# A change to a kernel

A Trainium2 kernel in raw Bass. Each change is traced through the code before it is run; then its result is given, and at the end why.

## The inputs

From the reference program:

~~~python
kernel_name = 'mk_perceiver_d2_seqx_r4_09e98b'
~~~

The reference program's inputs, by name, type and shape:

~~~text
x: float32 [8, 64, 256]
ctx_1024: float32 [8, 1024, 256]
fside_Bx16xSxS2_0: float32 [8, 16, 64, 1024]
L0_xattn_Wq: float32 [256, 256]
L0_xattn_Wk: float32 [256, 256]
L0_xattn_Wv: float32 [256, 256]
L0_xattn_Wo: float32 [256, 256]
L0_xattn_W1: float32 [1024, 256]
L0_xattn_b1: float32 [1024]
L0_xattn_W2: float32 [256, 1024]
L0_xattn_b2: float32 [256]
L0_xattn_g1: float32 [256]
L0_xattn_be1: float32 [256]
L0_xattn_g2: float32 [256]
L0_xattn_be2: float32 [256]
L0_attn_Ww: float32 [256, 256]
L0_attn_Wr: float32 [256, 256]
L0_attn_decay: float32 [4]
L0_attn_log_alpha: float32 [4]
L0_ffn_Wg: float32 [8, 256, 1024]
L0_ffn_Wu: float32 [8, 256, 1024]
L0_ffn_Wd: float32 [8, 1024, 256]
L1_xattn_Wq: float32 [256, 1024]
L1_xattn_Wkv: float32 [256, 2048]
L1_xattn_Wout: float32 [1024, 256]
L1_xattn_bout: float32 [256]
L1_attn_W_qkv: float32 [768, 256]
L1_attn_W_proj: float32 [256, 256]
L1_attn_b_proj: float32 [256]
L1_attn_ln_gamma: float32 [256]
L1_attn_ln_beta: float32 [256]
L1_attn_spatial_centers: float32 [256, 2]
L1_ffn_Wr: float32 [8, 256]
L1_ffn_br: float32 [8]
L1_ffn_W1: float32 [8, 1024, 256]
L1_ffn_b1: float32 [8, 1024]
L1_ffn_W2: float32 [8, 256, 1024]
L1_ffn_b2: float32 [8, 256]
~~~

## The kernel

This version passes the check below. Parts that the changes do not touch are left out, as marked.

~~~python
import numpy as np
import concourse.bass as bass
from concourse import mybir
from concourse.alu_op_type import AluOpType as ALU
F32 = mybir.dt.float32
F32R = mybir.dt.float32r
ACT = mybir.ActivationFunctionType
AX = mybir.AxisListType
P = 128
B, S, D = 8, 64, 256
TOK = B * S
NT = TOK // P
KC = D // P
KEYS = 1024
KT = KEYS // P
H, DK = 16, 16
FF, FC = 1024, 8
# ... lines 18 to 20 left out
MH, MD = 4, 64
# ... lines 22 to 27 left out
def const_layout():
# ... lines 29 to 57 left out
    at, where, cols = 0, {}, []
# ... lines 59 to 67 left out
TILES = [("T", 6, 1), ("T", 6, 0), ("K", 2), ("K", 3), ("T", 7, 1), ("T", 7, 0), ("T", 0, 1), ("T", 0, 0),
# ... lines 69 to 78 left out
class Chain:
    def __init__(self, eng, sem):
        self.eng, self.sem, self.base, self.n = eng, sem, 0, 0
    def add(self, ins):
# ... lines 83 to 86 left out
    def step(self, ins):
        self.add(ins)
        self.sync()
    def enter(self, i, per):
        self.before, self.per = self.base + self.n, per
# ... lines 92 to 95 left out
def perceiver(nc, A, out):
    sems = {}
    def sem(name):
        if name not in sems:
            sems[name] = nc.alloc_semaphore(name)
        return sems[name]
# ... lines 102 to 104 left out
    x_tok = sb("x_tok", NT, D)
    xn_tok = sb("xn_tok", NT, D)
    y_tok = sb("y_tok", NT, D)
    tmp_tok = sb("tmp_tok", NT, D)
    xnT = sb("xnT", KC, TOK)
    aT = sb("aT", KC, TOK)
# ... lines 111 to 118 left out
    PS = nc.alloc_psum_tensor("PS", [P, 8, 512], F32)
    def C(name):
        a, b = CONST_AT[name]
        return consts[:, a:b]
    class Carve:
        def __init__(self, at=0):
# ... lines 125 to 143 left out
    def bank(n, k=1):
        return PS[:, n:n + k, :].rearrange("p a b -> p (a b)")
    def bcast(ap, axis, shape):
        return ap.unsqueeze(axis).to_broadcast([ap.shape[0], *shape])
# ... lines 148 to 160 left out
    ca.at = after_w
# ... lines 162 to 180 left out
    MT, IT, T, TT, CT, X = (cb(MH, NT, P) for _ in range(6))
    vb, vnew = cb(NT, D), cb(NT, D)
    rkT, wkT = cb(KC, TOK), cb(KC, B, S)
    ssq, rinvB = cb(NT * MH), cb(NT * MH)
    cc = Carve(cb.at)
    CW = 6 * P
    stage = [cc(FC, CW) for _ in range(2)]
    cc = Carve(0)
    w_h, w_l = carve_r(cc, "w_h", 4, CW), carve_r(cc, "w_l", 4, CW)
    h_h, h_l = carve_r(cc, "h_h", 4, TOK), carve_r(cc, "h_l", 4, TOK)
    sg, hm = cc(2, TOK), cc(2, TOK)
    assert cc.at <= cb.at
    cd = Carve()
    U = cd(KC, XH, TOK)
    wv1, wo1 = cd(KC, FF), cd(FC, D)
    after_wo1 = cd.at
    wq1, wkT1 = cd(KC, FF), cd(FC, D)
    hT_flat = hT[:].rearrange("p a b -> p (a b)")
    ctxT1 = [cd(KC, KEYS), hT_flat[:, 0:KC * KEYS].rearrange("p (k n) -> p k n", k=KC)]
    ctxG = [cd(GRP, D), hT_flat[:, KC * KEYS:].rearrange("p (g n) -> p g n", g=GRP)]
    Ub = cd(KC, GRP, P)
    after_ub = cd.at
    Ub0 = [Ub[:, 0], tmp_tok[:].rearrange("p a b -> p (a b)").rearrange("p (g n) -> p g n", g=GRP)]
    Z, PTx = cd(2, 4, P), cd(2, 4, P)
# ... lines 205 to 220 stand in the diff
    wf1 = [wblk[:, j, 0:KC * FF].rearrange("p (k n) -> p k n", k=KC) for j in range(3)]
    wf2 = [wblk[:, j, KC * FF:KC * FF + FC * D].rearrange("p (k n) -> p k n", k=FC) for j in range(3)]
    bf1 = [wblk[:, j, KC * FF + FC * D:] for j in range(3)]
    wrt, b2f = cf(KC, NEXP), cf(D)
    logit, eq8, oh8 = cf(NT, NEXP), cf(NT, NEXP), cf(NT, NEXP)
    top = cf(NT)
    ohT8 = cf(TOK)
    over, blocks8 = cf(NEXP, NT), cf(NEXP)
    ends3, ends, starts3, starts = cf(NEXP, NEXP), cf(NEXP), cf(NEXP, NEXP), cf(NEXP)
    ended, owner, owner_row = cf(NB, NEXP), cf(NB), cf(NB)
# ... lines 231 to 233 left out
    placeT = cf(TOK)
    xg = cf(KC, P)
    hb = cf(FC, P)
    xn_h, xn_l = carve_r(cf, "xn_h", NT, D), carve_r(cf, "xn_l", NT, D)
    pick = carve_r(cf, "pick", 3, NT, P)
    pickT = carve_r(cf, "pickT", 3, TOK)
    yb_h, yb_l = carve_r(cf, "yb_h", D), carve_r(cf, "yb_l", D)
    rows = nc.alloc_sbuf_tensor_at("rows", [P, NB], mybir.dt.int32, offset=arena_base + 4 * cf.at)
    cf(NB)
    def ln_stats(dve, ch, src, tiles):
        for t in tiles:
            ch.add(dve.bn_stats(stats[:, t, :], src[:, t, :]))
    def ln_dve(dve, ch, k, src, dst, signal=None):
# ... lines 247 to 262 left out
    def tr_pe(pe, k, src, b0=0):
        for t in range(NT):
            pe.wait_ge(sem("tr_src"), NT * (k - 1) + t + 1)
            for kc in range(KC):
                last = pe.transpose(PS[:, b0 + kc, t * P:(t + 1) * P],
                                    src[:, t, kc * P:(kc + 1) * P], C("ident"))
                if t == NT - 1:
                    last.then_inc(sem("tr_ps"), 1)
    def tr_dve(dve, k, dst, b0=0, affine=None):
        dve.wait_ge(sem("tr_ps"), 2 * k - 1)
        if affine:
            dve.tensor_scalar(dst[:, 0], bank(b0), cols[:, 0:1], cols[:, 2:3], ALU.mult,
                              ALU.add).then_inc(sem("tr_sb"), 1)
        else:
            dve.tensor_copy(dst[:, 0], bank(b0)).then_inc(sem("tr_sb"), 1)
    def tr_act(act, k, dst, b0=0, affine=None):
        act.wait_ge(sem("tr_ps"), 2 * k)
        if affine:
            act.activation(dst[:, 1], bank(b0 + 1), ACT.Identity, scale=cols[:, 1:2],
                           bias=cols[:, 3:4]).then_inc(sem("tr_sb"), 1)
        else:
            act.copy(dst[:, 1], bank(b0 + 1)).then_inc(sem("tr_sb"), 1)
    def split_act(act, k, b0=0):
        act.wait_ge(sem("tr_ps"), 2 * k)
        for kc in range(KC):
            act.copy(xnT_h[:, kc], bank(b0 + kc)).then_inc(sem("tr_h"), 1)
    def split_dve(dve, n, b0=0):
        for kc in range(KC):
            dve.wait_ge(sem("tr_h"), 2 * n + kc - 1)
# ... lines 292 to 297 left out
    def tok_mm(pe, lhsT, rhs, b0, s, n=D):
        kk = lhsT.shape[1]
        for t in range(NT):
            for k in range(kk):
                last = pe.matmul(PS[:, b0 + t // 2, (t % 2) * D:(t % 2) * D + n],
                                 lhsT[:, k, t * P:(t + 1) * P], rhs[:, k, 0:n],
                                 start=k == 0, stop=k == kk - 1)
            if t % 2:
                last.then_inc(s, 1)
    def two(ap, i):
        return ap[:, 2 * i:2 * i + 2, :].rearrange("p a b -> p (a b)")
# ... lines 309 to 314 left out
    with nc.Block() as block:
        @block.sync
        def _(sp):
            sp.dma_start(x_tok[:], A["x"].rearrange("(t p) d -> p t d", p=P)).then_inc(sem("in_x"), 16)
            sp.dma_start(consts[:], A["consts"]).then_inc(sem("in_const"), 16)
            def w_in(dst, src, s):
                sp.dma_start(dst, src.rearrange("(k p) n -> p k n", p=P)).then_inc(sem(s), 16)
# ... lines 322 to 324 left out
            def context_in(b, first=False):
                if not first:
                    sp.wait_ge(sem("a_cl"), b * 2)
# ... lines 328 to 330 left out
            def bias_in(b, u, first=False):
                if not first:
                    sp.wait_ge(sem("a_tps0"), b * 8 + u - 7)
# ... lines 334 to 349 left out
            sp.wait_ge(sem("a_wkv"), 1)
            w_in(wo0, A["wo0"], "in_wo0")
            sp.wait_ge(sem("a_ot"), 2 * B + 1)
# ... lines 353 to 356 left out
            sp.wait_ge(sem("a2_o"), 2)
            with sp.Fori(0, NEXP // 2) as i:
                for e2 in range(2):
                    sp.wait_ge(sem("c_wl"), i * 16 + 8 * e2 + 8)
                    settle(sp)
                    sp.dma_start(stage[e2], A["wall"][bass.ds(i * 2 + e2, 1)].rearrange("a p c n -> p (a c) n"))\
                      .then_inc(sem(f"c_w{e2}"), 16)
            sp.wait_ge(sem("c_dn"), 4 + 8 * NEXP)
            w_in(wq1, A["wq1"], "in_wq1")
            w_in(wkT1, A["wkT1"], "in_wk1")
            w_in(wv1, A["wv1"], "in_wvo1")
            w_in(wo1, A["wo1"], "in_wvo1")
            with sp.Fori(0, B // 2) as i:
                for j in range(2):
                    b = i * 2 + j
                    sp.wait_ge(sem("d_sim"), b * 2 + 1)
                    settle(sp)
                    sp.dma_start(ctxT1[j], A["ctxT"][bass.ds(b, 1)].rearrange("a (k p) n -> p (a k) n", p=P))\
                      .then_inc(sem(f"d_ctxT{j}"), 16)
                    sp.wait_ge(sem("d_w"), b * 4 + 1)
# ... lines 377 to 383 stand in the diff
            w_in(wrt, A["wrt"], "in_wrt")
            sp.dma_start(b2f[0:NEXP], A["b2f"]).then_inc(sem("in_wrt"), 16)
            sp.wait_ge(sem("x_tok"), 6)
            sp.dma_start(out.rearrange("(t p) d -> p t d", p=P), x_tok[:]).then_inc(sem("stored"), 16)
            sp.wait_ge(sem("stored"), 16)
        @block.gpsimd
        def _(pool):
            def context(b, i, first=False):
                pool.wait_ge(sem("a_ctx_in"), b * 16 + 16)
                if not first:
                    pool.wait_ge(sem("a_vps"), b * 4 - 4)
                    settle(pool)
                for ki in range(KC):
                    pool.tensor_copy(ctx_h[i][:, ki], ctxT0[:, ki]).then_inc(sem("a_ch"), 1)
                context_low(b, i)
            def context_low(b, i):
                for ki in range(KC):
                    pool.wait_ge(sem("a_ch"), b * 2 + ki + 1)
                    pool.tensor_tensor(ctx_l[i][:, ki], ctxT0[:, ki], wide(ctx_h[i][:, ki]), ALU.subtract)\
                        .then_inc(sem("a_cl"), 1)
            def queries(b, i):
                for part, z in ((q_h, qz_h), (q_l, qz_l)):
                    pool.tensor_tensor(z[i][:], bcast(wide(part[:, :, bass.ds(b * S, S)]), 2, (KC, 2, S)),
                                       bcast(bcast(C("half2"), 1, (KC, 2)), 3, (KC, 2, S)), ALU.mult)\
# ... lines 408 to 422 left out
            pool.wait_ge(sem("d_ue0"), 2 * FC)
            def grouped(i, j):
                b = i * 2 + j
                pool.wait_ge(sem("d_sim"), b * 2 + 1)
                settle(pool)
                pool.tensor_copy(Ub0[j].rearrange("p g (h i) -> p g h i", i=GI),
                                 U[:, 0, :, bass.ds(b * S, S)].rearrange("p h (g i) -> p g h i", i=GI))\
                    .then_inc(sem("d_ub0"), 1)
            pool.wait_ge(sem("d_ub0"), 1)
            grouped(0, 1)
            with pool.Fori(1, B // 2) as i:
# ... lines 434 to 441 stand in the diff
                        pool.wait_ge(sem("e_y"), 1)
                    else:
                        pool.wait_ge(sem("e_yown"), 4 * i + n)
                    pool.tensor_tensor(pair(y_tok, i), pair(y_tok, i), vec(v), ALU.mult if n == 0 else ALU.add)\
                        .then_inc(sem("e_yown"), 1)
                pool.wait_ge(sem("e_yown"), 4 * i + 3)
                pool.tensor_tensor(pair(x_tok, i), pair(x_tok, i), pair(y_tok, i), ALU.add)\
                    .then_inc(sem("e_yown"), 1)
            pool.wait_ge(sem("f_rows"), 1)
            for k in range(NB):
                if k >= 3:
                    pool.wait_ge(sem("f_dn"), k - 2)
                pool.indirect_dma_start(wblk[:, k % 3, :], None, A["wf"],
                                        bass.IndirectOffsetOnAxis(ap=rows[:, k:k + 1], axis=0))\
                    .then_inc(sem(f"f_w{k % 3}"), 16)
        @block.tensor
        def _(pe):
# ... lines 459 to 463 left out
            tr_pe(pe, 1, xn_tok)
            pe.wait_ge(sem("in_wq0"), 16)
            pe.wait_ge(sem("tr_sb"), 2)
# ... lines 467 to 471 left out
            def tile_free(b, *tile, first=False, last_batch=False, tail=False):
                at, early = TILES.index(tile), False
                while True:
                    at -= 3
                    if at < 0:
                        if early:
                            return
                        at, early = at + len(TILES), True
# ... lines 480 to 510 left out
            def scores(b, i, p):
                if p % 2 == 0:
                    pe.wait_ge(sem("a_kl"), b * 4 + p + 2)
                if p == 0:
                    pe.wait_ge(sem("a_qz"), b * 2 + 2)
                pe.wait_ge(sem("a_z"), b * 8 + 2 * p + 2)
                kc = p // 2
                for half in range(2):
                    c = slice(half * 512, (half + 1) * 512)
                    for n, (q, k) in enumerate(((qz_h, kT_h), (qz_h, kT_l), (qz_l, kT_h))):
                        for j2 in range(2):
                            j = 2 * (p % 2) + j2
                            r = slice(32 * j, 32 * j + 32)
                            last = pe.matmul(bank(2 * j2 + half), q[i][r, kc].rearrange("p a b -> p (a b)"),
                                             k[r, kc, c], start=n == 0, stop=n == 2)
                            if half and n == 2:
                                last.then_inc(sem("a_s"), 1)
# ... lines 528 to 536 left out
            def weighted(b, kc):
                if kc == 0:
                    pe.wait_ge(sem("a_vev"), b * 4 + 4)
                for g in range(2):
                    pe.wait_ge(sem(f"a_tev{g}"), b * 8 + 4 * kc + 4)
                pe.wait_ge(sem("a_ot"), b * 2 + kc + 1)
                for kt in range(KT):
                    for j in range(4):
                        pe.matmul(PS[32 * j:32 * j + 32, 7, 0:P],
                                  v0[:, kt, kc * P + 32 * j:kc * P + 32 * j + 32],
                                  pT[:, j, kt, :], start=kt == 0, stop=kt == KT - 1)
                pe.wait_ge(sem("a_rl"), b * 2 + kc + 1)
                for j in range(4):
                    last = pe.matmul(PS[32 * j:32 * j + 32, 7, P:P + S], rdiag[:, j, :], C("pick64"),
                                     start=True, stop=True)
                last.then_inc(sem("a_pv"), 1)
# ... lines 553 to 605 left out
            tok_mm(pe, aT, wo0, 0, sem("a2_o"))
            tr_pe(pe, 2, tmp_tok, 4)
            pe.wait_ge(sem("in_w12"), 32)
            pe.wait_ge(sem("tr_sb"), 4)
# ... lines 610 to 617 left out
            tok_mm(pe, hT, w2_0, 4, sem("a2_y"))
            tr_pe(pe, 3, xn_tok)
            pe.wait_ge(sem("in_wwr"), 32)
            pe.wait_ge(sem("tr_sb"), 6)
            tok_mm(pe, xnT, ww, 2, sem("b_v"))
            tr_pe(pe, 4, tmp_tok, 4)
            pe.wait_ge(sem("tr_sb"), 8)
# ... lines 625 to 671 left out
            pe.wait_ge(sem("tr_sb"), 10)
            tok_mm(pe, aT, wr, 2, sem("b_out"))
            tr_pe(pe, 6, xn_tok)
            pe.wait_ge(sem("tr_l"), 2)
            def down(i, s, start=False, stop=False):
                pe.wait_ge(sem("c_hl"), i * 16 + s + 1)
                for t in range(NT):
                    tk = slice(t * P, (t + 1) * P)
# ... lines 680 to 702 left out
            pe.wait_ge(sem("tr_sb"), 12)
# ... lines 704 to 713 left out
            for c in range(FC):
# ... lines 715 to 717 left out
                for dc in range(KC):
                    for h2 in range(2):
                        if c:
                            pe.wait_ge(sem(f"d_ue{dc}"), 2 * (c - 1) + h2 + 1)
                        r = slice(64 * h2, 64 * h2 + 64)
                        pe.matmul(bank(2 + 2 * h2 + dc), wkT1[r, c, dc * P:(dc + 1) * P], qs1[r, c % 2, :],
                                  start=True, stop=True).then_inc(sem(f"d_u{dc}"), 1)
# ... lines 725 to 738 left out
            def sums(i, j):
# ... lines 740 to 746 left out
                for hf in range(2):
                    pe.wait_ge(sem("d_te"), b * 2 + hf + 1)
                    for dc in range(KC):
                        pe.wait_ge(sem(f"d_we{dc}"), b * 2 + hf + 1)
# ... lines 751 to 767 left out
            for c in range(FC):
                if c >= 2:
                    pe.wait_ge(sem("d_oe"), c - 1)
                for ki in range(KC):
                    for h2 in range(2):
                        last = pe.matmul(PS[64 * h2:64 * h2 + 64, c % 2, :],
                                         wv1[:, ki, (2 * c + h2) * XD:(2 * c + h2 + 1) * XD],
                                         U[:, ki, 2 * c + h2, :], start=ki == 0, stop=ki == KC - 1)
                last.then_inc(sem("d_o"), 1)
            pe.wait_ge(sem("d_oe"), FC)
            tok_mm(pe, hT, wo1, 2, sem("d_out"))
# ... lines 779 to 826 stand in the diff
                    last = pe.matmul(PS[:, 2, t * NEXP:(t + 1) * NEXP], xnT[:, ki, t * P:(t + 1) * P],
                                     wrt[:, ki, :], start=ki == 0, stop=ki == KC - 1)
            last.then_inc(sem("f_log"), 1)
            pe.wait_ge(sem("f_oh8"), 1)
            counts = lambda a, b: PS[:, 4, a * NEXP:b * NEXP]
            chose = lambda a, b: oh8[:, a:b, :].rearrange("p t e -> p (t e)")
            pe.matmul(counts(0, NT + 1), zero8, C("column")[:, 0:(NT + 1) * NEXP], start=True, stop=False)
            pe.matmul(counts(0, NT), C("earlier"), chose(0, NT), start=False, stop=False)
            for back in range(1, NT + 1):
                last = pe.matmul(counts(back, NT + 1), C("ones"), chose(0, NT + 1 - back), start=False,
                                 stop=back == NT)
            last.then_inc(sem("f_count"), 1)
            for t in range(NT):
                last = pe.transpose(PS[0:NEXP, 3, t * P:(t + 1) * P], oh8[:, t, :], C("ident"))
            last.then_inc(sem("f_oht"), 1)
            def gather(k, j):
                pe.wait_ge(sem("f_pick"), k + 1)
                for kc in range(KC):
                    for t in range(NT):
                        for part in (xn_h, xn_l):
                            last = pe.matmul(PS[:, 0, kc * P:(kc + 1) * P], part[:, t, kc * P:(kc + 1) * P],
# ... lines 848 to 859 left out
            def step(i, j, first=False, last_step=False):
                k = i * 3 + j
                pe.wait_ge(sem(f"f_w{j}"), i * 16 + 16)
                pe.wait_ge(sem("f_xg"), k + 1)
                for c in range(FC):
                    for ki in range(KC):
                        last = pe.matmul(PS[:, 1 + c // 4, (c % 4) * P:(c % 4 + 1) * P],
                                         wf1[j][:, ki, c * P:(c + 1) * P], xg[:, ki, :],
                                         start=ki == 0, stop=ki == KC - 1)
                    if c % 4 == 3:
                        last.then_inc(sem("f_upd" if c // 4 else "f_upa"), 1)
                if not first:
                    scatter(k - 1, (j + 2) % 3)
                if not last_step:
                    gather(k + 1, (j + 1) % 3)
                for c in range(FC):
                    pe.wait_ge(sem("f_hd" if c // 4 else "f_ha"), k * 4 + c % 4 + 1)
                    last = pe.matmul(PS[:, 5, 0:D], hb[:, c, :], wf2[j][:, c, :], start=c == 0, stop=c == FC - 1)
                last.then_inc(sem("f_dn"), 1)
# ... lines 879 to 897 left out
        def _(act):
            act.sem_inc(sem("d_we1"), 2)
            ln_act(act, 1)
            def context(ki):
                act.wait_ge(sem("a_ctx_in"), 16)
                act.copy(ctx_h[0][:, ki], ctxT0[:, ki]).then_inc(sem("a_ch"), 1)
            tr_act(act, 1, xnT)
            act.wait_ge(sem("in_wkv0"), 32)
            act.copy(wk_h[:], wk0).then_inc(sem("a_wkvh"), 1)
            act.copy(wv_h[:], wv0).then_inc(sem("a_wkvh"), 1)
            context(0)
            context(1)
            for mo in range(KC):
                act.wait_ge(sem("a_qps"), mo + 1)
                act.mul(qT0[:, mo], bank(2 + mo), DK ** -0.5).then_inc(sem("a_qsb"), 1)
            for mo in range(KC):
                act.wait_ge(sem("a_qsb"), mo + 1)
                act.copy(q_h[:, mo], qT0[:, mo]).then_inc(sem("a_qh"), 1)
# ... lines 916 to 923 left out
            def exps(b, u):
                act.wait_ge(sem("a_z"), b * 8 + u + 3)
                act.activation(ring[:, u, :], ring[:, u, :], ACT.Exp, bias=nmax0[:, u:u + 1], scale=-1.0,
                               accum_out=rsum0[:, u:u + 1]).then_inc(sem("a_exp"), 1)
# ... lines 928 to 975 left out
            act.activation(ed, dec, ACT.Exp, scale=-1.0).then_inc(sem("b_functions"), 1)
            act.wait_ge(sem("b_arguments"), 1)
            act.activation(lg, small[:, 56:60], ACT.Ln).then_inc(sem("b_functions"), 1)
            act.activation(alpha, lal, ACT.Exp).then_inc(sem("b_functions"), 1)
# ... lines 980 to 994 left out
            for i in range(2):
                act.wait_ge(sem("b_v"), i + 1)
                act.copy(two(vb, i), bank(2 + i)).then_inc(sem("b_copied"), 1)
            act.wait_ge(sem("tr_ps"), 8)
            act.copy(rkT[:, 1], bank(5))
            act.copy(wkT[:, 1, :, 1:S], bank(5).rearrange("p (b s) -> p b s", b=B)[:, :, 0:S - 1])\
               .then_inc(sem("tr_sb"), 1)
            for h in range(MH):
                act.wait_ge(sem("b_gram"), h + 1)
                act.copy(IT[:, h].rearrange("p a b -> p (a b)"), bank(4 + h)).then_inc(sem("b_copied"), 1)
            for k in range(1, LEVELS):
                for h in range(MH):
                    act.wait_ge(sem("b_x"), 4 * (k - 1) + h + 1)
                    act.copy(X[:, h].rearrange("p a b -> p (a b)"), bank(h)).then_inc(sem("b_xsb"), 1)
            for i in range(2):
                act.wait_ge(sem("b_vn"), i + 1)
                act.copy(two(vnew, i), bank(4 + i)).then_inc(sem("b_vnsb"), 1)
            tr_act(act, 5, aT)
            ln_act(act, 5)
            def weights(i, s):
# ... lines 1015 to 1017 left out
                act.copy(w_h[:, s % 4, :], stage[s // 8 % 2][:, s % 8, :]).then_inc(sem("c_wh"), 1)
            def experts(i, last_two=False):
                for s in range(16):
# ... lines 1021 to 1026 left out
                    act.copy(h_h[:, s % 4, :], hm[:, s % 2, :]).then_inc(sem("c_hh"), 1)
# ... lines 1028 to 1035 left out
            def queries(c):
# ... lines 1037 to 1040 left out
                act.mul(qs1[:, c % 2, :], bank(c % 2), XD ** -0.5).then_inc(sem("d_qs"), 1)
            queries(0)
            for c in range(FC):
                if c + 1 < FC:
                    queries(c + 1)
                for h2 in range(2):
                    act.wait_ge(sem("d_u1"), 2 * c + h2 + 1)
                    act.copy(U[:, 1, 2 * c + h2, :], bank(3 + 2 * h2)).then_inc(sem("d_ue1"), 1)
            act.wait_ge(sem("d_ue0"), 2 * FC)
            act.copy(Ub0[0].rearrange("p g (h i) -> p g h i", i=GI),
                     U[:, 0, :, 0:S].rearrange("p h (g i) -> p g h i", i=GI)).then_inc(sem("d_ub0"), 1)
            def exps(b):
                for hf in range(2):
                    act.wait_ge(sem("d_z"), b * 2 + hf + 3)
                    for g in range(4):
                        last = act.activation(Z[:, hf, g, :], Z[:, hf, g, :], ACT.Exp, bias=mx1[:, hf, g:g + 1],
                                              scale=-1.0, accum_out=rs1[:, hf, g:g + 1])
                    last.then_inc(sem("d_e"), 1)
            def transposed(b):
                for hf in range(2):
                    act.wait_ge(sem("d_t"), b * 2 + hf + 3)
                    act.copy(PTx[:, hf].rearrange("p a b -> p (a b)"), bank(2 + hf)).then_inc(sem("d_te"), 1)
            def summed(b):
                for hf in range(2):
                    act.wait_ge(sem("d_w"), b * 4 + hf * 2 + 7)
                    act.copy(U[:, 1, :, bass.ds(b * S + hf * 32, 32)].rearrange("p h (g i) -> p g h i", g=4),
                             PS[:, 5 + 2 * hf, :].rearrange("p (g h i) -> p g h i", g=4, h=XH))\
                       .then_inc(sem("d_we1"), 1)
            exps(0)
            with act.Fori(1, B) as b:
                transposed(b - 1)
                exps(b)
                summed(b - 1)
            transposed(B - 1)
            summed(B - 1)
            for c in range(FC):
                act.wait_ge(sem("d_o"), c + 1)
                act.copy(hT[:, c, :], bank(c % 2)).then_inc(sem("d_oe"), 1)
# ... lines 1079 to 1116 stand in the diff
            act.copy(ohT8[0:NEXP], PS[0:NEXP, 3, :]).then_inc(sem("f_ohs"), 1)
            def tokens(k):
                act.wait_ge(sem("f_x"), k + 1)
                act.copy(xg.rearrange("p a b -> p (a b)"), PS[:, 0, 0:KC * P]).then_inc(sem("f_xg"), 1)
            def result(k):
                act.wait_ge(sem("f_dn"), k + 1)
                act.copy(yb_h[:], PS[:, 5, 0:D]).then_inc(sem("f_yh"), 1)
            def step(i, j, first=False, last_step=False):
                k = i * 3 + j
                if not first:
                    result(k - 1)
                act.wait_ge(sem(f"f_w{j}"), i * 16 + 16)
                act.wait_ge(sem("f_upa"), k + 1)
                for c in range(4):
                    act.activation(hb[:, c, :], PS[:, 1, c * P:(c + 1) * P], ACT.Relu, bias=bf1[j][:, c:c + 1])\
                       .then_inc(sem("f_ha"), 1)
                if not last_step:
                    tokens(k + 1)
            tokens(0)
            act.wait_ge(sem("f_place"), 1)
            act.copy(placeT, bank(4)).then_inc(sem("f_placeT"), 1)
# ... lines 1138 to 1147 left out
        def _(dve):
            ch = Chain(dve, sem("dve_own"))
# ... lines 1150 to 1159 left out
            ln_dve(dve, ch, 1, x_tok, xn_tok, sem("tr_src"))
            tr_dve(dve, 1, xnT)
            def key(b, n):
                c = slice((n % 2) * 512, (n % 2 + 1) * 512)
                dve.wait_ge(sem("a_kh"), b * 4 + n + 1)
                dve.tensor_tensor(kT_l[:, n // 2, c], bank(tile_bank("K", n)), wide(kT_h[:, n // 2, c]),
                                  ALU.subtract).then_inc(sem("a_kl"), 1)
# ... lines 1167 to 1171 left out
            def inverse(b, kc):
                dve.wait_ge(sem("a_exp"), b * 8 + 4 * kc + 4)
                ch.step(dve.reciprocal(rinv0, rsum0[:, 4 * kc:4 * kc + 4]))
                dve.tensor_tensor(rdiag, bcast(rinv0, 2, (4, 32)), bcast(C("pair32"), 1, (4, 32)),
                                  ALU.mult).then_inc(sem("a_rl"), 1)
            def outputs(b, kc):
                dve.wait_ge(sem("a_pv"), b * 2 + kc + 1)
                ch.step(dve.tensor_scalar(osel, PS[:, 7, 0:S], C("half2")[:, 0:1], None, ALU.mult))
                ch.step(dve.scalar_tensor_tensor(osel2, PS[:, 7, S:2 * S], C("half2")[:, 1:2], osel,
                                                 ALU.mult, ALU.add))
                dve.tensor_tensor(aT[:, kc, bass.ds(b * S, S)], osel2, PS[:, 7, P:P + S], ALU.mult)\
                   .then_inc(sem("a_ot"), 1)
            def scores(b, u, settled):
                dve.wait_ge(sem("a_s"), b * 8 + u + 1)
                dve.wait_ge(sem(f"a_bias_in{u}"), b * 16 + 16)
                if not settled:
                    settle(dve)
                dve.tensor_tensor_reduce(out=ring[:, u, :], in0=bank(2 * (u % 2), 2), in1=ring[:, u, :],
                                         scale=-1.0, scalar=3e38, op0=ALU.add, op1=ALU.min,
                                         accum_out=nmax0[:, u:u + 1]).then_inc(sem("a_z"), 1)
# ... lines 1192 to 1227 left out
            dve.tensor_tensor(wk_l[:], wk0, wide(wk_h[:]), ALU.subtract).then_inc(sem("a_wkv"), 1)
            dve.tensor_tensor(wv_l[:], wv0, wide(wv_h[:]), ALU.subtract).then_inc(sem("a_wkv"), 1)
            for mo in range(KC):
                dve.wait_ge(sem("a_qh"), mo + 1)
# ... lines 1232 to 1255 left out
            ln_dve(dve, ch, 2, y_tok, tmp_tok, sem("tr_src"))
# ... lines 1257 to 1284 left out
            dve.sem_inc(sem("x_tok"), 1)
            ln_stats(dve, ch, x_tok, range(NT))
            ln_dve(dve, ch, 4, x_tok, xn_tok, sem("tr_src"))
            tr_dve(dve, 3, xnT)
            heads = lambda ap: ap[:].rearrange("p t (h d) -> p (t h) d", h=MH)
            dve.wait_ge(sem("tr_src"), 3 * NT)
            ch.step(dve.tensor_tensor(tmp_tok[:], xn_tok[:], xn_tok[:], ALU.mult))
            dve.reduce_sum(ssq, heads(tmp_tok), axis=AX.X).then_inc(sem("b_arguments"), 1)
# ... lines 1293 to 1295 left out
            dve.tensor_tensor(heads(tmp_tok), heads(xn_tok), bcast(rinvB, 2, (NT * MH, MD)), ALU.mult)\
               .then_inc(sem("tr_src"), NT)
            dve.wait_ge(sem("tr_ps"), 7)
            ch.add(dve.tensor_copy(rkT[:, 0], bank(4)))
            dve.tensor_copy(wkT[:, 0, :, 1:S], bank(4).rearrange("p (b s) -> p b s", b=B)[:, :, 0:S - 1])\
               .then_inc(sem("tr_sb"), 1)
            tiles = lambda ap: bcast(ap, 1, (NT, P))
            for h in range(MH):
# ... lines 1304 to 1307 left out
                ch.add(dve.tensor_tensor(T[:, h], tiles(C("ident")), T[:, h], ALU.subtract))
                ch.step(dve.tensor_tensor(TT[:, h], MT[:, h], tiles(C("up0")), ALU.mult))
                ch.add(dve.tensor_tensor(TT[:, h], tiles(C("ident")), TT[:, h], ALU.subtract))
                dve.tensor_tensor(CT[:, h], MT[:, h], tiles(C("up1")), ALU.mult).then_inc(sem("b_ct"), 1)
            for k in range(1, LEVELS):
                for h in range(MH):
# ... lines 1314 to 1316 left out
                    if k == LEVELS - 1:
                        dve.tensor_tensor(TT[:, h], TT[:, h], new_tt, ALU.subtract).then_inc(sem("b_inv"), 1)
# ... lines 1319 to 1323 left out
            for h in range(MH):
                dve.wait_ge(sem("b_copied"), 3 + h)
                dve.tensor_tensor(IT[:, h], IT[:, h], tiles(decayed[:, h, :]), ALU.mult).then_inc(sem("b_inv"), 1)
            dve.wait_ge(sem("b_functions"), 3)
            for i in range(2):
                dve.wait_ge(sem("b_o"), i + 1)
                dve.tensor_tensor(pair(tmp_tok, i).rearrange("p t (h d) -> p t h d", h=MH),
                                  PS[:, 6 + i, :].rearrange("p (t h d) -> p t h d", t=2, h=MH),
                                  bcast(bcast(small[:, 52:56], 1, (2, MH)), 3, (2, MH, MD)), ALU.mult)\
                   .then_inc(sem("tr_src"), 2)
# ... lines 1334 to 1340 left out
            dve.sem_inc(sem("x_tok"), 1)
            ln_dve(dve, ch, 5, x_tok, xn_tok, sem("tr_src"))
            def weights(i, s):
                dve.wait_ge(sem("c_wh"), i * 16 + s + 1)
                dve.tensor_tensor(w_l[:, s % 4, :], stage[s // 8 % 2][:, s % 8, :], wide(w_h[:, s % 4, :]),
                                  ALU.subtract).then_inc(sem("c_wl"), 1)
# ... lines 1347 to 1367 left out
            dve.sem_inc(sem("x_tok"), 1)
            ln_stats(dve, ch, x_tok, range(NT))
            ln_dve(dve, ch, 6, x_tok, xn_tok, sem("tr_src"))
            tr_dve(dve, 7, xnT)
            for c in range(FC):
                for h2 in range(2):
                    dve.wait_ge(sem("d_u0"), 2 * c + h2 + 1)
                    dve.tensor_copy(U[:, 0, 2 * c + h2, :], bank(2 + 2 * h2)).then_inc(sem("d_ue0"), 1)
# ... lines 1376 to 1380 left out
            def scores(b):
                for hf in range(2):
                    dve.wait_ge(sem("d_sim"), b * 2 + hf + 4)
                    dve.wait_ge(sem("d_t"), b * 2 + hf + 1)
                    settle(dve)
                    for g in range(4):
                        last = dve.tensor_tensor_reduce(out=Z[:, hf, g, :], in0=PS[:, hf, g * P:(g + 1) * P],
                                                        in1=C("group"), scale=-1.0, scalar=3e38, op0=ALU.add,
                                                        op1=ALU.min, accum_out=mx1[:, hf, g:g + 1])
                    last.then_inc(sem("d_z"), 1)
# ... lines 1391 to 1403 left out
            dve.wait_ge(sem("d_ue1"), 2 * FC)
            grouped(0)
            scores(0)
            grouped(1)
            probabilities(0)
            with dve.Fori(1, B - 1) as b:
                ch.enter(b - 1, 2)
                scores(b)
# ... lines 1412 to 1415 left out
            scores(B - 1)
            probabilities(B - 1)
            summed(B - 2)
            summed(B - 1)
            ch.step(dve.tensor_tensor(pair(x_tok, 0), pair(x_tok, 0), vec(V_BOUT), ALU.add))
            ch.step(dve.tensor_tensor(pair(x_tok, 1), pair(x_tok, 1), vec(V_BOUT), ALU.add))
            for i in range(2):
                dve.wait_ge(sem("d_out"), i + 1)
                ch.step(dve.tensor_tensor(two(x_tok, i), bank(2 + i), two(x_tok, i), ALU.add))
                ln_stats(dve, ch, x_tok, (2 * i, 2 * i + 1))
            ch.sync()
            dve.sem_inc(sem("x_tok"), 1)
            ln_dve(dve, ch, 7, x_tok, xn_tok, sem("tr_src"))
# ... lines 1429 to 1482 stand in the diff
                                      ALU.add))
            ch.step(dve.reduce_max(top, logit, axis=AX.X))
            ch.step(dve.tensor_tensor(eq8, logit, bcast(top, 2, (NT, NEXP)), ALU.is_equal))
            ch.step(dve.tensor_tensor(eq8, eq8, bcast(C("first"), 1, (NT, NEXP)), ALU.mult))
            ch.step(dve.reduce_max(top, eq8, axis=AX.X))
            dve.tensor_tensor(oh8, eq8, bcast(top, 2, (NT, NEXP)), ALU.is_equal).then_inc(sem("f_oh8"), 1)
            dve.wait_ge(sem("f_xnh"), 1)
            dve.tensor_tensor(xn_l[:], xn_tok[:], wide(xn_h[:]), ALU.subtract).then_inc(sem("f_xnl"), 1)
            dve.wait_ge(sem("f_count"), 1)
            ch.step(dve.tensor_tensor(over, bcast(PS[:, 4, NT * NEXP:(NT + 1) * NEXP], 2, (NEXP, NT)),
                                      bcast(C("full"), 1, (NEXP, NT)), ALU.is_gt))
            ch.step(dve.reduce_sum(blocks8, over, axis=AX.X))
            square = lambda ap: ap.rearrange("p (a b) -> p a b", a=NEXP)
            ch.add(dve.tensor_tensor(ends3, bcast(blocks8, 1, (NEXP, NEXP)), square(C("upto")), ALU.mult))
            ch.step(dve.tensor_tensor(starts3, bcast(blocks8, 1, (NEXP, NEXP)), square(C("before")), ALU.mult))
            ch.add(dve.reduce_sum(ends, ends3, axis=AX.X))
            ch.step(dve.reduce_sum(starts, starts3, axis=AX.X))
            ch.step(dve.tensor_tensor(ended, bcast(ends, 1, (NB, NEXP)), bcast(C("block"), 2, (NB, NEXP)), ALU.is_le))
            ch.step(dve.reduce_sum(owner, ended, axis=AX.X))
            ch.step(dve.tensor_scalar(owner, owner, float(NEXP - 1), float(P), ALU.min, ALU.mult))
            ch.step(dve.tensor_scalar(owner_row, owner, C("row")[:, 0:1], None, ALU.add))
            dve.tensor_copy(rows[:], owner_row).then_inc(sem("f_rows"), 1)
            ch.step(dve.tensor_tensor(place3, PS[:, 4, 0:NT * NEXP].rearrange("p (t e) -> p t e", t=NT),
                                      bcast(starts, 1, (NT, NEXP)), ALU.add))
# ... lines 1507 to 1517 left out
            def result(k):
                dve.wait_ge(sem("f_yh"), k + 1)
                dve.tensor_tensor(yb_l[:], PS[:, 5, 0:D], wide(yb_h[:]), ALU.subtract).then_inc(sem("f_yl"), 1)
            def step(i, j, first=False, last_steps=False):
                k = i * 3 + j
                if not first:
                    result(k - 1)
                dve.wait_ge(sem(f"f_w{j}"), i * 16 + 16)
                dve.wait_ge(sem("f_upd"), k + 1)
                for c in range(4):
                    dve.tensor_scalar(hb[:, 4 + c, :], PS[:, 2, c * P:(c + 1) * P], bf1[j][:, 4 + c:5 + c], 0.0,
                                      ALU.add, ALU.max).then_inc(sem("f_hd"), 1)
                if not last_steps:
                    picks(k + 2, (j + 2) % 3)
                picksT(k, j)
            picks(0, 0)
            dve.tensor_tensor(placed, bcast(C("ident"), 1, (NT, P)), bcast(place, 2, (NT, P)), ALU.mult)\
# ... lines 1535 to 1550 left out
            dve.sem_inc(sem("x_tok"), 1)
# ... lines 1552 to 1595 left out
~~~

## The check

Each version is built for the chip and then run in the instruction-level simulator with its race detector on. The run must end, and the outputs must be finite and agree with the reference within bounds. A version can fail by a data race, a semaphore race, a deadlock, NaN or inf, wrong values, a read of memory that it has not written, or a refusal by the build. The simulator fills memory that was never written with NaN and refuses most reads of bytes that still belong to an earlier tile.

## Change 1, to the kernel above

~~~diff
--- before.py
+++ after.py
@@ -205,16 +205,16 @@
     qs1 = cd(2, TOK)
     mx1, rs1, ri1 = cd(2, 4), cd(2, 4), cd(2, 4)
     ce = Carve()
-    wqkv, wproj = ce(KC, 3 * D), ce(KC, D)
     qTe = ce(KC, TOK)
-    kTz = ce(KC, 8, TOK)
+    kz = ce(KC, 2, TOK)
     Ze = ce(NT, H, S)
-    PzT = ce(2, H, P)
-    mxe, rie = ce(NT, H), ce(NT, H)
+    PT = ce(NT, H // 2, P)
+    mxe, rie = ce(NT, H), ce(KC, TOK)
     assert ce.at <= after_wo1
     ce = Carve(after_wo1)
-    Pz = ce(NT, H, P)
-    ve = ce(NT, H, DK + 1)
+    wqkv, wproj = ce(KC, 3 * D), ce(KC, D)
+    ce.at = after_wo1 + 2 * KC * FF
+    vpair = ce(B, H // 2, 2, DK)
     assert ce.at <= after_ub
     cf = Carve()
     wblk = cf(3, ROW1)
@@ -377,7 +377,8 @@
                     settle(sp)
                     sp.dma_start(ctxG[j], A["ctxG"][bass.ds(b, 1)].rearrange("a p g n -> p (a g) n"))\
                       .then_inc(sem(f"d_ctxG{j}"), 16)
-            sp.wait_ge(sem("x_tok"), 4)
+            for dc in range(KC):
+                sp.wait_ge(sem(f"d_u{dc}"), 2 * FC)
             w_in(wqkv, A["wqkv"], "in_wqkv")
             w_in(wproj, A["wproj"], "in_wproj")
             sp.wait_ge(sem("x_tok"), 5)
@@ -434,8 +435,7 @@
                 grouped(i, 0)
                 grouped(i, 1)
             pool.wait_ge(sem("d_w"), 4 * B + 5)
-            pool.memset(Pz, 0.0)
-            pool.memset(ve, 1.0).then_inc(sem("e_set"), 1)
+            pool.memset(vpair, 0.0).then_inc(sem("e_set"), 1)
             for i in range(2):
                 for n, v in enumerate((V_LNG, V_LNB, V_BPROJ)):
                     if n == 0:
@@ -779,48 +779,86 @@
             tr_pe(pe, 8, xn_tok)
             pe.wait_ge(sem("tr_sb"), 14)
             pe.wait_ge(sem("in_wqkv"), 16)
-            for mo in range(4):
+            for kc in range(KC):
+                for qk in range(2):
+                    for ki in range(KC):
+                        w = slice(qk * D + kc * P, qk * D + (kc + 1) * P)
+                        last = pe.matmul(bank(4 + 2 * kc + qk), wqkv[:, ki, w], xnT[:, ki],
+                                         start=ki == 0, stop=ki == KC - 1)
+                    last.then_inc(sem("e_qk"), 1)
+            wv_pairs = wqkv[:, :, 2 * D:3 * D].rearrange("p k (g h d) -> p k g h d", h=2, d=DK)
+            for b in range(B):
                 for ki in range(KC):
-                    last = pe.matmul(bank(2 + mo), wqkv[:, ki, mo * P:(mo + 1) * P], xnT[:, ki],
-                                     start=ki == 0, stop=ki == KC - 1)
-                last.then_inc(sem("e_qk"), 1)
-            tok_mm(pe, xnT, wqkv[:, :, 2 * D:3 * D], 6, sem("e_v"))
-            pe.wait_ge(sem("e_qsb"), 4)
-            pe.wait_ge(sem("e_ksb"), 2)
-            for t in range(NT):
+                    for h2 in range(2):
+                        last = pe.matmul(PS[64 * h2:64 * h2 + 64, b // 4, (b % 4) * P:(b % 4 + 1) * P],
+                                         xnT[:, ki, b * S:(b + 1) * S], wv_pairs[:, ki, :, h2, :],
+                                         start=ki == 0, stop=ki == KC - 1)
+                if b % 4 == 3:
+                    last.then_inc(sem("e_v"), 1)
+            def scores(t):
                 for kc in range(KC):
                     for b2 in range(2):
                         tk = slice((2 * t + b2) * S, (2 * t + b2 + 1) * S)
-                        last = pe.matmul(PS[64 * b2:64 * b2 + 64, 2 * t + kc, :], qTe[:, kc, tk],
-                                         kTz[:, kc, :, tk], start=True, stop=True)
-                    last.then_inc(sem("e_s"), 1)
+                        for j in range(4):
+                            r, c = slice(32 * j, 32 * j + 32), (t % 2) * D + kc * P
+                            last = pe.matmul(PS[64 * b2:64 * b2 + 64, 4 * (1 - t // 2) + j, c:c + P],
+                                             qTe[r, kc, tk], kz[r, kc, :, tk], start=True, stop=True)
+                last.then_inc(sem("e_s"), 1)
+            pe.wait_ge(sem("e_qsb"), 2)
+            pe.wait_ge(sem("e_ksb"), 2)
+            scores(0)
+            scores(1)
+            pe.wait_ge(sem("e_vsb"), 4)
+            scores(2)
+            scores(3)
             def turned(t):
-                pe.wait_ge(sem("e_e"), 2 * t + 2)
-                for g in range(4):
-                    if t == 0:
-                        pe.wait_ge(sem("e_z"), g + 1)
-                    else:
-                        pe.wait_ge(sem(f"e_te{g % 2}"), 2 * t + g // 2 - 1)
-                    for hh in range(4):
-                        last = pe.transpose(PS[:, g, hh * P:(hh + 1) * P], Pz[:, t, 4 * g + hh, :], C("ident"))
+                pe.wait_ge(sem("e_e"), t + 1)
+                if t < 2:
+                    pe.wait_ge(sem("e_z"), 2)
+                for g in range(2):
+                    if t >= 2:
+                        pe.wait_ge(sem("e_te"), 2 * (t - 2) + g + 1)
+                    for n in range(4):
+                        last = pe.transpose(PS[:, 4 + 2 * (t % 2) + g, n * P:(n + 1) * P],
+                                            Ze[:, t, 8 * g + 2 * n:8 * g + 2 * n + 2, :].rearrange("p a b -> p (a b)"),
+                                            C("ident"))
                     last.then_inc(sem("e_t"), 1)
+            def weighted(t):
+                for kc in range(KC):
+                    for j in range(4):
+                        pe.matmul(PS[32 * j:32 * j + 32, 2 + kc, t * P:(t + 1) * P], C("pair32"),
+                                  PT[:, t, 2 * j + kc, :], start=True, stop=True)
+                for kc in range(KC):
+                    for b2 in range(2):
+                        b = 2 * t + b2
+                        for j in range(4):
+                            last = pe.matmul(PS[32 * j:32 * j + 32, kc, b * S:(b + 1) * S],
+                                             vpair[:, b, 4 * kc + j].rearrange("p h d -> p (h d)"),
+                                             PT[:, t, 2 * j + kc, b2 * S:(b2 + 1) * S], start=True, stop=True)
+                last.then_inc(sem("e_o"), 1)
             turned(0)
+            turned(1)
+            turned(2)
+            pe.wait_ge(sem("e_z"), 4)
             for t in range(NT):
-                if t + 1 < NT:
-                    turned(t + 1)
-                pe.wait_ge(sem("e_te0"), 2 * t + 2)
-                pe.wait_ge(sem("e_te1"), 2 * t + 2)
-                pe.wait_ge(sem("e_z"), 5 + t)
-                for h in range(H):
-                    last = pe.matmul(PS[:, 4 + t, h * (DK + 1):(h + 1) * (DK + 1)],
-                                     PzT[:, t % 2, h, :], ve[:, t, h, :], start=True, stop=True)
-                last.then_inc(sem("e_o"), 1)
-            tr_pe(pe, 9, tmp_tok, 0)
+                if t == 2:
+                    turned(3)
+                if t < 3:
+                    pe.wait_ge(sem("e_te"), 2 * t + 2)
+                else:
+                    pe.wait_ge(sem("e_te3"), 2)
+                weighted(t)
+            pe.wait_ge(sem("in_wproj"), 16)
+            for t in range(NT):
+                if t % 2 == 0:
+                    pe.wait_ge(sem("e_a"), t // 2 + 1)
+                for k in range(KC):
+                    last = pe.matmul(PS[:, 4 + t // 2, (t % 2) * D:(t % 2 + 1) * D], aT[:, k, t * P:(t + 1) * P],
+                                     wproj[:, k], start=k == 0, stop=k == KC - 1)
+                if t % 2:
+                    last.then_inc(sem("e_out"), 1)
+            tr_pe(pe, 9, xn_tok)
             pe.wait_ge(sem("tr_sb"), 16)
-            pe.wait_ge(sem("in_wproj"), 16)
-            tok_mm(pe, aT, wproj, 2, sem("e_out"))
-            tr_pe(pe, 10, xn_tok)
-            pe.wait_ge(sem("tr_sb"), 18)
             pe.wait_ge(sem("in_wrt"), 32)
             for t in range(NT):
                 for ki in range(KC):
@@ -1079,38 +1117,40 @@
             ln_act(act, 7)
             tr_act(act, 8, xnT)
             ln_act(act, 8)
-            for mo in range(KC):
-                act.wait_ge(sem("e_qk"), mo + 1)
-                act.mul(qTe[:, mo, :], bank(2 + mo), DK ** -0.5).then_inc(sem("e_qsb"), 1)
+            half2 = C("half2")
+            act.wait_ge(sem("e_qk"), 1)
+            act.mul(qTe[:, 0], bank(4), DK ** -0.5).then_inc(sem("e_qsb"), 1)
+            act.wait_ge(sem("e_qk"), 3)
+            act.mul(qTe[:, 1], bank(6), DK ** -0.5).then_inc(sem("e_qsb"), 1)
             act.wait_ge(sem("e_qk"), 4)
-            for h in range(8):
-                last = act.activation(kTz[:, 1, h, :], bank(5), ACT.Copy, scale=C("head8")[:, h:h + 1])
+            for h2 in range(2):
+                last = act.activation(kz[:, 1, h2, :], bank(7), ACT.Copy, scale=half2[:, h2:h2 + 1])
             last.then_inc(sem("e_ksb"), 1)
-            def exps(n):
-                act.wait_ge(sem("e_z"), n + 1)
-                hs = slice(8 * (n % 2), 8 * (n % 2) + 8)
-                for b2 in range(2):
-                    r = slice(64 * b2, 64 * b2 + 64)
-                    last = act.activation(Pz[r, n // 2, hs, 64 * b2:64 * b2 + 64], Ze[r, n // 2, hs, :], ACT.Exp)
-                last.then_inc(sem("e_e"), 1)
+            act.wait_ge(sem("e_set"), 1)
+            for n in range(2):
+                act.wait_ge(sem("e_v"), n + 1)
+                act.copy(vpair[0:S, 4 * n:4 * n + 4, :, 0, :],
+                         PS[0:S, n, :].rearrange("p (b g d) -> p b g d", b=4, d=DK)).then_inc(sem("e_vsb"), 1)
+            def exps(t):
+                act.wait_ge(sem("e_z"), t + 1)
+                z = Ze[:, t].rearrange("p a b -> p (a b)")
+                act.activation(z, z, ACT.Exp).then_inc(sem("e_e"), 1)
             def turned(t):
-                for g in (0, 2):
-                    act.wait_ge(sem("e_t"), 4 * t + g + 1)
-                    act.copy(PzT[:, t % 2, 4 * g:4 * g + 4, :].rearrange("p a b -> p (a b)"), bank(g))\
-                       .then_inc(sem("e_te0"), 1)
-            for n in range(4):
-                exps(n)
+                for g in range(2):
+                    act.wait_ge(sem("e_t"), 2 * t + g + 1)
+                    act.copy(PT[:, t, 4 * g:4 * g + 4, :].rearrange("p a b -> p (a b)"),
+                             bank(4 + 2 * (t % 2) + g)).then_inc(sem("e_te"), 1)
+            exps(0)
+            exps(1)
             turned(0)
-            for n in range(4, 6):
-                exps(n)
+            exps(2)
             turned(1)
-            for n in range(6, 8):
-                exps(n)
+            exps(3)
             turned(2)
-            turned(3)
-            tr_act(act, 9, aT)
+            act.wait_ge(sem("e_t"), 7)
+            act.copy(PT[:, 3, 0:4, :].rearrange("p a b -> p (a b)"), bank(6)).then_inc(sem("e_te3"), 1)
             ln_act(act, 9)
-            tr_act(act, 10, xnT)
+            tr_act(act, 9, xnT)
             act.copy(xn_h[:].rearrange("p a b -> p (a b)"), xn_tok[:].rearrange("p a b -> p (a b)"))\
                .then_inc(sem("f_xnh"), 1)
             act.wait_ge(sem("f_oht"), 1)
@@ -1429,54 +1469,42 @@
             tr_dve(dve, 8, xnT)
             ln_stats(dve, ch, xn_tok, range(NT))
             ln_dve(dve, ch, 8, xn_tok, y_tok).then_inc(sem("e_y"), 1)
-            dve.wait_ge(sem("e_qk"), 3)
-            dve.tensor_tensor(kTz[:, 0], bcast(bank(4), 1, (8, TOK)), bcast(C("head8"), 2, (8, TOK)),
+            dve.wait_ge(sem("e_qk"), 2)
+            dve.tensor_tensor(kz[:, 0], bcast(bank(5), 1, (2, TOK)), bcast(C("half2"), 2, (2, TOK)),
                               ALU.mult).then_inc(sem("e_ksb"), 1)
             dve.wait_ge(sem("e_set"), 1)
-            for i in range(2):
-                dve.wait_ge(sem("e_v"), i + 1)
-                dve.tensor_copy(ve[:, 2 * i:2 * i + 2, :, 0:DK],
-                                bank(6 + i).rearrange("p (t h d) -> p t h d", t=2, h=H)).then_inc(sem("e_qsb"), 1)
-            def scores(n):
-                t, hs = n // 2, slice(8 * (n % 2), 8 * (n % 2) + 8)
-                s3 = PS[:, n, :].rearrange("p (h k) -> p h k", h=8)
-                dve.wait_ge(sem("e_s"), n + 1)
-                ch.step(dve.reduce_max(mxe[:, t, hs], s3, axis=AX.X))
-                dve.tensor_tensor(Ze[:, t, hs, :], s3, bcast(mxe[:, t, hs], 2, (8, S)), ALU.subtract)\
-                   .then_inc(sem("e_z"), 1)
-            def turned(t):
-                for g in (1, 3):
-                    dve.wait_ge(sem("e_t"), 4 * t + g + 1)
-                    dve.tensor_copy(PzT[:, t % 2, 4 * g:4 * g + 4, :].rearrange("p a b -> p (a b)"), bank(g))\
-                       .then_inc(sem("e_te1"), 1)
-            def output(t):
-                dve.wait_ge(sem("e_o"), t + 1)
-                o = PS[:, 4 + t, 0:H * (DK + 1)].rearrange("p (h d) -> p h d", h=H)
-                ch.step(dve.reciprocal(rie[:, t, :], o[:, :, DK]))
-                dve.tensor_tensor(tmp_tok[:, t, :].rearrange("p (h d) -> p h d", h=H), o[:, :, 0:DK],
-                                  bcast(rie[:, t, :], 2, (H, DK)), ALU.mult).then_inc(sem("tr_src"), 1)
-            for n in range(6):
-                scores(n)
-            turned(0)
-            scores(6)
-            scores(7)
-            turned(1)
-            turned(2)
+            for n in range(2):
+                dve.wait_ge(sem("e_v"), n + 1)
+                dve.tensor_copy(vpair[S:P, 4 * n:4 * n + 4, :, 1, :],
+                                PS[S:P, n, :].rearrange("p (b g d) -> p b g d", b=4, d=DK)).then_inc(sem("e_vsb"), 1)
+            def scores(t):
+                s4 = PS[:, 4 * (1 - t // 2):4 * (1 - t // 2) + 4, (t % 2) * D:(t % 2 + 1) * D]\
+                    .rearrange("p j (c k) -> p j c k", k=S)
+                m4 = mxe[:, t].rearrange("p (j c) -> p j c", j=4)
+                dve.wait_ge(sem("e_s"), t + 1)
+                ch.step(dve.reduce_max(m4, s4, axis=AX.X))
+                dve.tensor_tensor(Ze[:, t].rearrange("p (j c) k -> p j c k", j=4), s4, bcast(m4, 3, (4, 4, S)),
+                                  ALU.subtract).then_inc(sem("e_z"), 1)
+            def output(n):
+                tk = slice(n * D, (n + 1) * D)
+                dve.wait_ge(sem("e_o"), 2 * n + 2)
+                ch.step(dve.reciprocal(rie[:, :, tk], PS[:, 2:4, tk]))
+                dve.tensor_tensor(aT[:, :, tk], PS[:, 0:2, tk], rie[:, :, tk], ALU.mult).then_inc(sem("e_a"), 1)
+            for t in range(NT):
+                scores(t)
             output(0)
-            turned(3)
+            dve.wait_ge(sem("e_t"), 8)
+            dve.tensor_copy(PT[:, 3, 4:8, :].rearrange("p a b -> p (a b)"), bank(7)).then_inc(sem("e_te3"), 1)
             output(1)
-            output(2)
-            output(3)
-            tr_dve(dve, 9, aT)
             dve.wait_ge(sem("e_yown"), 8)
             for i in range(2):
                 dve.wait_ge(sem("e_out"), i + 1)
-                ch.step(dve.tensor_tensor(two(x_tok, i), bank(2 + i), two(x_tok, i), ALU.add))
+                ch.step(dve.tensor_tensor(two(x_tok, i), bank(4 + i), two(x_tok, i), ALU.add))
                 ln_stats(dve, ch, x_tok, (2 * i, 2 * i + 1))
             ch.sync()
             dve.sem_inc(sem("x_tok"), 1)
             ln_dve(dve, ch, 9, x_tok, xn_tok, sem("tr_src"))
-            tr_dve(dve, 10, xnT)
+            tr_dve(dve, 9, xnT)
             dve.wait_ge(sem("f_log"), 1)
             router_b = bcast(vecs[:, V_RBR, 0:NEXP], 1, (NT, NEXP))
             ch.step(dve.tensor_tensor(logit, PS[:, 2, 0:NT * NEXP].rearrange("p (t e) -> p t e", t=NT), router_b,
~~~

### Trace

1. Inventory, in diff order.
- Layout: `wqkv`, `wproj` move to `after_wo1`; `kz`, `PT`, `vpair` replace `kTz`, `PzT`, `Pz`, `ve`; `rie` becomes (KC, TOK).
- sync: `x_tok` 4 is replaced by `d_u0`, `d_u1` at 2*FC.
- gpsimd: one memset, of `vpair`.
- tensor: q/k go to banks 4-7, v to banks 0-1; scores go four banks per t; `turned` uses banks 4-7; `weighted` uses banks 0-3; projection uses banks 4-5; the tenth transpose becomes the ninth.
- scalar and vector: matching evacuations; `e_te`, `e_te3`, `e_a` are new; `e_te0`, `e_te1` go.

2. Space. `qTe` 1024 + `kz` 2048 + `Ze` 4096 + `PT` 4096 + `mxe` 64 + `rie` 1024 = 12352 words. `after_wo1` is at least wv1 + wo1 (4096) plus `U`, where `XH` is FF/XD = 16 if XD is 64, so U is 16384. Both asserts have ample room. `wqkv` 1536 + `wproj` 512 = 2048, exactly the bytes of `wq1`. `vpair`, 8*8*2*16 = 2048 words, starts 4096 past `after_wo1`, on `ctxT1[0]`.

3. Does the early weight DMA overwrite live `wq1`? Each u-matmul does `.then_inc(sem(f"d_u{dc}"), 1)`: 8 chunks * 2 halves = 16 per dc, equal to `2 * FC`. The query matmuls that read `wq1` feed these through `qs1`, and the Trainium skill states that matmuls complete in program order. So 16 on both semaphores follows the last read of `wq1`. Closed.

4. `vpair` memset: `pool.wait_ge(sem("d_w"), 4 * B + 5)` is 37, the same value `summed(7)` waits for at hf=1 (28+2+7). The reads of `ctxT1[0]` for batch 6 are earlier. Both writers of its halves wait `e_set`. Act fills partitions 0-63 and DVE 64-127; they read one bank together, but in different quadrants, which the Trainium skill says may be accessed at the same time.

5. Transpose numbering. `tr_pe(pe, 9, xn_tok)` needs `tr_src` 33..36; eight earlier rounds give 32 and `ln_dve(..., 9, ..., sem("tr_src"))` adds four. `tr_sb` 16 follows 14 by two evacuations. `tr_dve(9)` needs `tr_ps` 17 and `tr_act(9)` needs 18. Consistent.

6. q/k evacuation. `e_qk` 1..4 means banks 4, 5, 6, 7 finished. Act reads 4, 6, 7 and DVE reads 5. PE then waits `e_qsb` 2 (two act.mul) and `e_ksb` 2 (one act, one dve), so banks 4-7 are free before `scores(0)`.

7. Layout of values. Output bank j, column `(t%2)*256 + kc*128 + h2*64 + k`; `Ze` index is 4j + 2kc + h2. The transposed pair is 2j+kc, and `PT[:, t, 2 * j + kc, :]` matches. The head is 8kc+2j+h2, and `vpair[:, b, 4 * kc + j]` with zeros off the diagonal matches. `pair32` acted earlier as the half-to-16-columns selector, so the denominators land on rows 32j+16*h2+d. Values look right. Every DVE instruction has only one PSUM tensor input.

8. Row tiles: j selects rows 32j and bank j within the group, so two row tiles never share a bank in `scores`. Closed by `4 * (1 - t // 2) + j`.

9. Does DVE read a bank that PE is still writing? PE runs `scores(0)` then `scores(1)` with nothing between. For t=0 the writes are to banks 4,5,6,7, columns 0-255; the last matmul raises `e_s` to 1. For t=1 they are to the same banks 4-7, columns 256-511, both 64-row halves. DVE does `dve.wait_ge(sem("e_s"), t + 1)`, so at 1 it starts `reduce_max` over `PS[:, 4:8, 0:256]`, all partitions, then the subtraction from the same banks. No semaphore holds `scores(1)` until DVE is done, and DVE does not wait for `e_s` 2 before t=0.

10. Do the disjoint columns close this? The Trainium skill's PSUM page says no: a TensorE write and a VectorE read in one bank and quadrant collide even at disjoint columns, with an error and wrong data, and guarding must be by bank × quadrant. `pe.wait_ge(sem("e_vsb"), 4)` comes only after `scores(1)` and so cannot separate the two. DVE's own `vpair` copies precede its scores, which may delay it but does not order it behind `scores(1)`.

11. Second trip: `scores(2)` and `scores(3)` write banks 0-3 back to back, after `e_vsb` 4. DVE at `e_s` 3 reads banks 0-3, columns 0-255, while t=3 writes columns 256-511. The same pattern.

12. Output: `output(0)` waits `e_o` 2 and reads `PS[:, 2:4, 0:256]` and `PS[:, 0:2, 0:256]`. After `weighted(1)`, PE does `turned(3)`, waits `e_te` 6, then `weighted(2)` writes banks 0-3 at columns 256-383. Its waits concern act only; `e_a` is first awaited in the projection. Unordered again.

13. The unchanged code signals by finished bank: `tok_mm` increments only at `t % 2`, and the removed scores used one bank per increment. The change packs two tokens' tiles into one set of banks while signalling per tile.

14. Deadlock? PE: turned 0, 1, 2 need `e_e` 1, 2, 3 and `e_te` 1, 2 for the third. Act: exps 0, 1, turned 0, exps 2, turned 1, exps 3, turned 2. Every wait has an earlier producer. `turned(3)` needs `e_te` 3, 4, and act's `turned(1)` supplies those. `e_t` 7 and 8 feed `e_te3` 2 before `weighted(3)`. DVE reaches that copy after `output(0)`, needing only `e_o` 2. No cycle.

15. Other reuse: `turned(0)` and `turned(1)` overwrite banks 4-7 after `e_z` 2; `weighted` overwrites 0-3 after `e_z` 4; the projection writes banks 4-5 after `e_te` 6. All closed. `wrt` overlays the tail of `rie`, but is loaded after `x_tok` 5.

16. Weighing: addressing, counts and arithmetic hold. The open fault is PE writing banks 4-7 for t=1 while DVE reads them for t=0, repeated for t=2/3 and `output(0)`. The bytes are disjoint, so a byte-only detector would stay silent, which keeps some chance of a pass. The forecast is a PSUM bank conflict, met first between `scores(1)` on PE and `scores(0)` on DVE.

Verdict before the run: it fails with a data race (chance of passing: 36 in 100).

### Result

The version failed with a data race.

~~~text
PsumBankConflict: PSUM bank conflict (core 0): DVE READ(PS) and the earlier PE WRITE(PS) both use PSUM bank 4, partitions 0-31, and nothing orders them: the earlier instruction is PE instruction #4509 and engine DVE is only synchronized with PE instructions through #4500.
Prior Instruction I-3817 :  PE Matmult out=[dt.float32@PS_set+2432:[[4096, 64], [1, 128]]] in=[dt.float32@arena_set+2176:[[36000, 32], [512, 2], [1, 64]], dt.float32@arena_set+640:[[36000, 32], [1, 64]]] start_tensor_calc=True stop_tensor_calc=True tile_size=(32, 64) tile_position=(0, 0) 
Current Instruction I-6641 : DVE TensorReduce wait:S[e_s]>=1 out=[dt.float32@arena_set+11264:[[36000, 128], [1, 16]]] in=[dt.float32@PS_set+2048:[[4096, 128], [512, 4], [64, 4], [1, 64]]] op=AluOpType.max axis=AxisListType.X  update:S[dve_own]++1
~~~

## Trying a fix

Step 9 already found this fault: the message's PE write is a `scores` matmul, its `TensorReduce` behind `S[e_s]>=1` is `reduce_max`, and both use bank 4. Steps 11 and 12 name the same slip at banks 0-3. A repair can separate pairs before `reduce_max` and order `output(0)` before `weighted(2)`.

~~~diff
--- before.py
+++ after.py
@@ -844,4 +844,5 @@
                 if t == 2:
                     turned(3)
+                    pe.wait_ge(sem("e_a"), 1)
                 if t < 3:
                     pe.wait_ge(sem("e_te"), 2 * t + 2)
@@ -1482,5 +1483,5 @@
                     .rearrange("p j (c k) -> p j c k", k=S)
                 m4 = mxe[:, t].rearrange("p (j c) -> p j c", j=4)
-                dve.wait_ge(sem("e_s"), t + 1)
+                dve.wait_ge(sem("e_s"), 2 * (t // 2) + 2)
                 ch.step(dve.reduce_max(m4, s4, axis=AX.X))
                 dve.tensor_tensor(Ze[:, t].rearrange("p (j c) k -> p j c k", j=4), s4, bcast(m4, 3, (4, 4, S)),
~~~

The waits on `e_s` become 2, 2, 4, 4, so DVE reads four banks only after both tiles are written. PE issues all four tiles without needing `e_z`, so no cycle arises. `e_a` 1 comes from `output(0)`, which needs only `e_o` 2 and precedes DVE's `e_te3` copy. All three overlaps close and the value layout is untouched. The remaining risk is a fault in addressing or reuse of the arena that the first conflict hid. Chance of passing: 80 in 100.

The patched version passed the check.

The run confirms that the two waits satisfy the check; it was not run on a chip. No run tested either hunk alone, so the need for the `e_a` wait rests on the code. The patch cures the fault. It gives up the overlap of a pair's first score read with its second tile, and of `output(0)` with `weighted(2)`. By the code, giving tiles t=0 and 1 of `weighted` other banks than tiles t=2 and 3 would keep the latter.

## Why change 1 failed

The deciding rule, which the message applies and the PSUM page cited in step 10 gives, is that a TensorE write and a VectorE read of one bank and quadrant need ordering even at disjoint columns. The earlier kernel gave each `e_s` increment its own bank, `2 * t + kc`, and each `e_o` increment its own, `4 + t`. By that page two such accesses at the same time raise an error and the read mostly gets wrong data, so the results on a chip would be at risk.

The trace in hindsight. The forecast was right. Steps 9 and 10 decided it, and both hold. The result settles the doubt in step 16: for a TensorE write and a VectorE read in PSUM the checker works by bank and partitions, not bytes.

Steps 11 and 12 also hold by the code, though the message names neither. In the patched version `2 * (t // 2) + 2` also orders t=2 and t=3, and PE waits `e_a` 1 before `weighted(2)`.

Steps 3 and 4 lean on left-out matmuls that read `wq1` and `ctxT1[0]`; the `wrt` overlay in step 15 leans on the unprinted `ROW1`.

To carry over. When a change packs two or more tiles into one PSUM bank but signals before the last is written, check whether the reader so released can run while TensorE writes the next. Order by bank and quadrant, not by columns.
